# A change to a kernel

A Trainium2 kernel in raw Bass. Each change is traced through the code before it is run; then its result is given, and at the end why.

## The inputs

From the reference program:

~~~python
kernel_name = 'mk_xattn_ffn_d1_seqx_r8_ed7b4d'
~~~

The reference program's inputs, by name, type and shape:

~~~text
x: float32 [2, 512, 128]
ctx_1024: float32 [2, 32, 128]
L0_xattn_Wq: float32 [128, 128]
L0_xattn_bq: float32 [128]
L0_xattn_Wk: float32 [128, 128]
L0_xattn_bk: float32 [128]
L0_xattn_Wv: float32 [128, 128]
L0_xattn_bv: float32 [128]
L0_xattn_Wo: float32 [128, 128]
L0_xattn_bo: float32 [128]
L0_ffn_gate_weight: float32 [32, 128]
L0_ffn_e_score_correction_bias: float32 [32]
L0_ffn_experts_gate_up: float32 [32, 128, 128]
L0_ffn_experts_down: float32 [32, 128, 64]
L0_ffn_shared_gate_w: float32 [128, 128]
L0_ffn_shared_up_w: float32 [128, 128]
L0_ffn_shared_down_w: float32 [128, 128]
~~~

## The kernel

This version passes the check below. Parts that the changes do not touch are left out, as marked.

~~~python
from contextlib import ExitStack
import concourse.bass as bass
from concourse import mybir
F32 = mybir.dt.float32
F32R = mybir.dt.float32r
BF16 = mybir.dt.bfloat16
ALU = mybir.AluOpType
ACT = mybir.ActivationFunctionType
AXIS_X = mybir.AxisListType.X
P = 128
B = 2
SEQ = 512
TPB = SEQ // P
T = B * SEQ
HEADS, HD, KEYS = 16, 8, 32
HPG = P // KEYS
HG = HEADS // HPG
VE_W = HPG * HD + HPG
EXPERTS, GROUPS, TOP_GROUPS, TOP_K = 32, 8, 4, 6
EPG = EXPERTS // GROUPS
ROUTE_SCALE = 2.5
INTER = 64
PAIRS = EXPERTS // 2
W_GU, W_D = 2 * P, P
W_PAIR = W_GU + W_D
K = 6
LOOPS = (PAIRS - K - 2) // 2
WARM = 9
UNITS = B * (PAIRS + 1)
AHEAD = B * K
SPREAD_BEHIND = [(AHEAD - 3, AHEAD - 2), (AHEAD - 1, AHEAD), (AHEAD + 1, AHEAD + 2), (AHEAD + 3,)]
PARTS = 3
W_CUTS = [0, 3, K, 11, PAIRS + 1]
EPS = 1e-5
SENTINEL = -3.0e38
TAKEN = 3.0e38
SMALL = [("ctx4T", B * P), ("wk", P), ("wv", P), ("wq", P), ("wo", P), ("bq", 1), ("bk", 1),
         ("bv", P), ("bo", P), ("gate", EXPERTS), ("ebias", EXPERTS)]
def columns(names):
    at, where = 0, {}
    for name, n in names:
        where[name] = (at, at + n)
        at += n
    return where, at
SMALL_AT, SMALL_W = columns(SMALL)
def xattn_moe(nc, x_tok, small_in, weights_in, out_t):
    ctx = ExitStack()
    with ctx:
        def sb(name, shape, dt=F32):
            return ctx.enter_context(nc.sbuf_tensor(name, shape, dt))
        def sem(name):
            return ctx.enter_context(nc.semaphore(name))
# ... lines 53 to 55 left out
        def part(name):
            return small[:, SMALL_AT[name][0]:SMALL_AT[name][1]]
        eps_col = sb("eps_col", [P, 1])
        act_scratch = sb("act_scratch", [P, 1])
        warm = sb("warm", [P, SEQ], BF16)
        pool_scratch = sb("pool_scratch", [P, 1])
        ident = sb("ident", [P, P])
# ... lines 63 to 66 left out
        neg_pick_r = sb("neg_pick_r", [HEADS, HG, P], F32R)
        pick = sb("pick", [PARTS * EXPERTS, PAIRS * P], BF16)
        k_hi = sb("k_hi", [P, B * KEYS], F32R)
        k_lo = sb("k_lo", [P, B * KEYS])
# ... lines 71 to 87 left out
        smax_t = sb("smax_t", [HEADS, T], F32R)
        probs = sb("probs", [P, B, HG, SEQ])
        rden = sb("rden", [P, B * TPB, HG, HPG])
        att = sb("att", [P, T])
        att_t = sb("att_t", [P, T])
        y = sb("y", [P, T])
        stats2 = sb("stats2", [P, B * TPB, 6])
# ... lines 95 to 100 left out
        yn_lo = sb("yn_lo", [P, T], F32R)
        gate_hi = sb("gate_hi", [P, EXPERTS], F32R)
        gate_lo = sb("gate_lo", [P, EXPERTS], F32R)
        score_t = sb("score_t", [EXPERTS, T])
        sfc = sb("sfc", [P, B, TPB, EXPERTS])
        g_pad = GROUPS + TOP_GROUPS
        e_pad = EXPERTS + 8 - TOP_K
        g_max = sb("g_max", [P, B, TPB, g_pad])
        g_top = sb("g_top", [P, B, TPB, 8])
# ... lines 110 to 113 left out
        e_mark = sb("e_mark", [P, B, TPB, e_pad])
        chosen = sb("chosen", [P, B, TPB, EXPERTS])
        ch_sum = sb("ch_sum", [P, B, TPB])
        ch_sc = sb("ch_sc", [P, B, TPB])
        ch_rec = sb("ch_rec", [P, B, TPB])
        comb = sb("comb", [P, B, TPB, EXPERTS])
        comb_r1 = sb("comb_r1", [P, B, TPB, EXPERTS])
        comb3 = sb("comb3", [P, B, TPB, PARTS, EXPERTS], BF16)
        comb_t = sb("comb_t", [PARTS * EXPERTS, T], BF16)
        r_hi = [sb(f"r_hi{p}", [P, W_PAIR], F32R) for p in range(K)]
        r_lo = [sb(f"r_lo{p}", [P, W_PAIR], F32R) for p in range(K)]
        w_hi = [sb(f"w_hi{s}", [P, W_PAIR], F32R) for s in range(2)]
        w_lo = [sb(f"w_lo{s}", [P, W_PAIR], F32R) for s in range(2)]
        act_g = [sb(f"act_g{b}", [P, SEQ]) for b in range(B)]
        gu = [sb(f"gu{n}", [P, SEQ]) for n in range(AHEAD)]
        h = [sb(f"h{b}", [P, SEQ]) for b in range(B)]
        h_hi = [sb(f"h_hi{b}", [P, SEQ], F32R) for b in range(B)]
        h_lo = [sb(f"h_lo{b}", [P, SEQ], F32R) for b in range(B)]
        result = att_t
        bank = [ctx.enter_context(nc.psum_tensor(f"bank{i}", [P, SEQ], F32)) for i in range(8)]
        kv_ps = bank[6]
# ... lines 135 to 159 left out
        probs_ready = sem("probs_ready")
        att_t_ready = sem("att_t_ready")
        yn_hi_ready = sem("yn_hi_ready")
        sigmoid_ready = sem("sigmoid_ready")
        comb_t_ready = sem("comb_t_ready")
        silu_ready = sem("silu_ready")
        up_read = sem("up_read")
        h_hi_ready = sem("h_hi_ready")
        gu_hi_ready = sem("gu_hi_ready")
# ... lines 169 to 178 left out
        r_lo_ready = sem("r_lo_ready")
        att_ready = sem("att_ready")
        y_ready = sem("y_ready")
        yn_ready = sem("yn_ready")
# ... lines 183 to 196 left out
        av_done = sem("av_done")
        att_t_done = sem("att_t_done")
        proj_done = sem("proj_done")
        yn_t_done = sem("yn_t_done")
        logits_done = sem("logits_done")
        score_back = sem("score_back")
        comb_t_done = sem("comb_t_done")
        gate_done = sem("gate_done")
        up_done = sem("up_done")
        spread_done = sem("spread_done")
        down_done = sem("down_done")
        def gated_up_to(n):
            return (gu_row0_ready, n + 1) if isinstance(n, int) and n < K else (gu_ready, n - K + 1)
        def routed_up_to(n):
            return None if n in (0, K) else n if n < K else n - 1
        def tile_of(tensor, b, t, w=P):
            i = b * TPB + t
            return tensor[:, i * w:(i + 1) * w]
        def row(tensor, b):
            return tensor[:, b * SEQ:(b + 1) * SEQ]
        def keys_of(keys, b):
            return keys[:, b * KEYS:(b + 1) * KEYS].bitcast(F32).unsqueeze(1).broadcast_to([P, HEADS, KEYS])
        def router_scores(b):
            return bank[6 + b][:, SEQ // 2:SEQ // 2 + TPB * EXPERTS].rearrange("p (t e) -> p t e", t=TPB)
        def head_mask():
            return head_of_row[:].unsqueeze(2).broadcast_to([P, HEADS, KEYS])
        block = ctx.enter_context(nc.Block())
        @block.sync
        def _(sp):
            for b in range(B):
                sp.dma_start(row(x, b), x_tok[:, b * SEQ:(b + 1) * SEQ]).then_inc(x_in[b], 16)
            for n, (lo, hi) in enumerate(zip(W_CUTS, W_CUTS[1:])):
                sp.dma_start(raw_w[:, lo * W_PAIR:hi * W_PAIR],
                             weights_in[:, lo * W_PAIR:hi * W_PAIR]).then_inc(w_in[n], 16)
            for b in range(B):
                sp.wait_ge(result_ready[b], 1)
                sp.dma_start(out_t[:, b * SEQ:(b + 1) * SEQ], row(result, b)).then_inc(out_done, 16)
            sp.wait_ge(out_done, 16 * B)
        @block.gpsimd
        def _(pool):
            steps = [0]
            def step(ins):
                steps[0] += 1
                ins.then_inc(pool_step, 1)
                pool.wait_ge(pool_step, steps[0])
# ... lines 242 to 281 left out
            for b in range(B):
                pool.wait_ge(x_in[b], 16)
                nc.gpsimd.tensor_tensor(row(xb, b).rearrange("p (t f) -> p t f", t=TPB),
                                        row(x, b).rearrange("p (t f) -> p t f", t=TPB),
                                        part("bo").unsqueeze(1).broadcast_to([P, TPB, P]),
                                        ALU.add).then_inc(xb_ready, 1)
# ... lines 288 to 291 left out
            step(nc.gpsimd.memset(pick[:], 0.0))
            for k in range(PARTS):
                step(nc.gpsimd.affine_select(out=pick[:], in_=pick[:], compare_op=ALU.not_equal, fill=1.0,
                                             base=-k * EXPERTS, pattern=[[-2, PAIRS], [-1, 2], [0, INTER]],
                                             channel_multiplier=1))
            nc.gpsimd.memset(pool_scratch[:], 0.0).then_inc(pick_set, 1)
            def low_part(n, j, src=None):
                pool.wait_ge(h_hi_ready, n + 1)
                nc.gpsimd.tensor_tensor(h_lo[j][:], (src or h[j])[:], h_hi[j][:].bitcast(F32),
                                        ALU.subtract).then_inc(h_lo_ready, 1)
            def gated(n):
                pool.wait_ge(silu_ready, n + 1)
                pool.wait_ge(up_read, n + 1)
                nc.gpsimd.tensor_tensor(gu[n][:], gu[n][:], act_g[n % 2][:], ALU.mult).then_inc(gu_row0_ready, 1)
            def deviation(b):
                v = slice(b * TPB, (b + 1) * TPB)
                pool.wait_ge(var_ready, B + b + 1)
                step(nc.gpsimd.tensor_scalar(var_eps[:, v], mv2[:, v, 1], EPS, 0.0, ALU.add, ALU.add))
                nc.gpsimd.tensor_tensor(rstd2[:, v], var_eps[:, v], minus_half[:], ALU.pow).then_inc(rstd_ready, 1)
# ... lines 311 to 322 left out
            for n in range(3, B * (K + 2)):
                low_part(n, n % 2, gu[n] if n == K else None)
            with pool.Fori(0, LOOPS) as it:
                for u in range(2 * B):
# ... lines 327 to 329 left out
        def _(act):
            act.dma_start(small[:], small_in[:, :]).then_inc(small_in_s, 16)
            def deviation(n, m, b):
                act.wait_ge(var_ready, n)
                nc.scalar.activation(std[:, b * TPB:(b + 1) * TPB], m[:, b * TPB:(b + 1) * TPB, 1], ACT.Sqrt,
                                     bias=eps_col[:]).then_inc(std_ready, 1)
            def evacuate(dst, src, wait, n, ready):
                act.wait_ge(wait, n)
                nc.scalar.activation(dst, src, ACT.Copy).then_inc(ready, 1)
            def query(b):
                act.wait_ge(q_done, b + 1)
                nc.scalar.activation(row(q_hi, b), bank[2 + b][:], ACT.Identity,
                                     bias=part("bq")).then_inc(q_hi_ready, 1)
            def exps(b, g):
                act.wait_ge(score_t_done, b * HG + g + 1)
                nc.scalar.activation(probs[:, b, g], bank[4 + g % 2][:], ACT.Exp,
                                     scale=HD ** -0.5).then_inc(probs_ready, 1)
            def sigmoid(b):
                act.wait_ge(logits_done, b + 1)
                nc.scalar.activation(score_t[:, b * SEQ:(b + 1) * SEQ], bank[6 + b][0:EXPERTS, :],
                                     ACT.Sigmoid).then_inc(sigmoid_ready, 1)
            tables = [0]
            def load_table(func):
                if tables[0]:
                    act.wait_ge(table, tables[0])
                tables[0] += 1
                nc.scalar.activation(act_scratch[:], eps_col[:], func).then_inc(table, 1)
            def weights_high(dst, pair, at, n, ready):
                nc.scalar.activation(dst, raw_w[:, bass.ds(pair * W_PAIR + at, n)], ACT.Copy).then_inc(ready, 1)
            def resident_high(pair):
                if pair in W_CUTS:
                    act.wait_ge(w_in[W_CUTS.index(pair)], 16)
                weights_high(r_hi[pair][:], pair, 0, W_PAIR, r_hi_ready)
            def silu(n, b, j, first=False):
                act.wait_ge(gate_done, n + 1)
                if not first:
                    act.wait_ge(*gated_up_to(n - 2))
                nc.scalar.activation(act_g[j][:], bank[2 + b][:], ACT.Silu).then_inc(silu_ready, 1)
            def up_out(n):
                act.wait_ge(up_done, n + 1)
                nc.scalar.activation(gu[n][:], bank[4 + n % 2][:], ACT.Copy).then_inc(up_read, 1)
            def high_part(n, j, first=False, weighted=None):
                if weighted is None:
                    act.wait_ge(*gated_up_to(n))
                else:
                    act.wait_ge(h_ready, weighted)
                if not first:
                    act.wait_ge(down_done, n - 1)
                src = gu[n] if weighted is None else h[j]
                nc.scalar.activation(h_hi[j][:], src[:], ACT.Copy).then_inc(h_hi_ready, 1)
            def split_high(n):
                high_part(n, n % 2, first=n < 2, weighted=routed_up_to(n))
            act.wait_ge(eps_set, 1)
            load_table(ACT.Sqrt)
            deviation(1, mv, 0)
            act.wait_ge(kv_done, 1)
            nc.scalar.activation(k_hi[:], kv_ps[:, 0:B * KEYS], ACT.Identity, bias=part("bk")).then_inc(k_hi_ready, 1)
            evacuate(row(xn_hi, 0), bank[0][:], xn_t_done, 1, xn_hi_ready)
            deviation(2, mv, 1)
            query(0)
            load_table(ACT.Exp)
            evacuate(row(xn_hi, 1), bank[1][:], xn_t_done, 2, xn_hi_ready)
            resident_high(0)
            evacuate(row(smax_t, 0), bank[0][0:HEADS, :], smax_t_done, 1, smax_t_ready)
            query(1)
            for g in range(HG):
                exps(0, g)
            resident_high(1)
            resident_high(2)
            evacuate(row(smax_t, 1), bank[1][0:HEADS, :], smax_t_done, 2, smax_t_ready)
            exps(1, 0)
            evacuate(row(att_t, 0), bank[2][:], att_t_done, 1, att_t_ready)
            resident_high(3)
            exps(1, 1)
            exps(1, 2)
            exps(1, 3)
            load_table(ACT.Sigmoid)
            resident_high(4)
            resident_high(5)
            evacuate(row(yn_hi, 0), bank[2][:], yn_t_done, 1, yn_hi_ready)
            sigmoid(0)
            load_table(ACT.Silu)
            silu(0, 0, 0, first=True)
            evacuate(row(att_t, 1), bank[3][:], att_t_done, 2, att_t_ready)
            up_out(0)
            silu(1, 0, 1, first=True)
            up_out(1)
            silu(2, 0, 0)
            up_out(2)
            split_high(0)
            silu(3, 0, 1)
            up_out(3)
            silu(4, 0, 0)
            evacuate(row(yn_hi, 1), bank[3][:], yn_t_done, 2, yn_hi_ready)
            up_out(4)
            load_table(ACT.Sigmoid)
            evacuate(row(comb_t, 0), bank[6][:].bitcast(BF16)[0:PARTS * EXPERTS, 0:SEQ],
                     comb_t_done, 1, comb_t_ready)
            up_out(5)
            sigmoid(1)
            split_high(1)
            load_table(ACT.Silu)
            silu(5, 0, 1)
            for n in range(K, AHEAD):
                if n == AHEAD - 2:
                    act.wait_ge(w_in[W_CUTS.index(K)], 16)
                    weights_high(w_hi[K % 2][:, 0:W_GU], K, 0, W_GU, gu_hi_ready)
                    evacuate(row(comb_t, 1), bank[7][:].bitcast(BF16)[0:PARTS * EXPERTS, 0:SEQ],
                             comb_t_done, 2, comb_t_ready)
                silu(n, 1, n % 2)
                split_high(n - K + 2)
            for arrived in w_in[W_CUTS.index(K) + 1:]:
                act.wait_ge(arrived, 16)
            for n in range(AHEAD, AHEAD + 2 * B):
                pair, b = n // B, n % B
                if b == 0:
                    if pair > K:
                        act.wait_ge(up_done, n)
                    weights_high(w_hi[1 - pair % 2][:, 0:W_GU], pair + 1, 0, W_GU, gu_hi_ready)
                split_high(SPREAD_BEHIND[n - AHEAD][0] - 1)
                silu(n, b, b)
                if n < AHEAD + 3:
                    split_high(SPREAD_BEHIND[n - AHEAD][0])
                if b == 1:
                    weights_high(w_hi[pair % 2][:, W_GU:W_PAIR], pair, W_GU, W_D, d_hi_ready)
            def pair_steps(pair, slot, last=False):
                n = pair * B
                if last:
                    act.wait_ge(down_done, n - 2)
                    weights_high(w_hi[slot][:, W_GU:W_PAIR], pair, W_GU, W_D, d_hi_ready)
                else:
                    act.wait_ge(up_done, n)
                    weights_high(w_hi[1 - slot][:, 0:W_GU], pair + 1, 0, W_GU, gu_hi_ready)
                silu(n, 0, 0)
                act.wait_ge(h_ready, n - 2)
                nc.scalar.activation(h_hi[1][:], h[1][:], ACT.Copy).then_inc(h_hi_ready, 1)
                silu(n + 1, 1, 1)
                if not last:
                    weights_high(w_hi[slot][:, W_GU:W_PAIR], pair, W_GU, W_D, d_hi_ready)
                high_part(n, 0, weighted=n - 1)
            with act.Fori(0, LOOPS) as it:
                for s in range(2):
                    pair_steps(it * 2 + (K + 2 + s), (K + 2 + s) % 2)
            pair_steps(PAIRS, PAIRS % 2, last=True)
            high_part(UNITS - 1, 1, weighted=UNITS - 2)
            act.wait_ge(down_done, UNITS)
            nc.scalar.activation(row(result, 1), bank[1][:], ACT.Copy).then_inc(result_ready[1], 1)
        @block.vector
        def _(dve):
            steps = [0]
            def mark(ins):
                steps[0] += 1
                ins.then_inc(vec_step, 1)
            def settle():
                dve.wait_ge(vec_step, steps[0])
            def step(ins):
                mark(ins)
                settle()
            def moments(src, st, out, b):
                for t in range(TPB):
                    mark(nc.vector.bn_stats(st[:, b * TPB + t], tile_of(src, b, t)))
                settle()
                for t in range(TPB):
                    last = nc.vector.bn_aggr(out[:, b * TPB + t], st[:, b * TPB + t])
                last.then_inc(var_ready, 1)
            def scaled(src, m, r, out, b, ready):
                for t in range(TPB):
                    i = b * TPB + t
                    nc.vector.tensor_scalar(tile_of(out, b, t), tile_of(src, b, t), m[:, i, 0:1], r[:, i:i + 1],
                                            ALU.subtract, ALU.mult).then_inc(ready, 1)
            def normalise(src, m, r, out, b, n, ready):
                v = slice(b * TPB, (b + 1) * TPB)
                dve.wait_ge(std_ready, n)
                step(nc.vector.reciprocal(r[:, v], std[:, v]))
                scaled(src, m, r, out, b, ready)
            def normalise_again(b):
                dve.wait_ge(rstd_ready, b + 1)
                scaled(y, mv2, rstd2, yn, b, yn_ready)
            def low_of(lo, hi, src, b, hi_ready, ready):
                dve.wait_ge(hi_ready, b + 1)
                nc.vector.tensor_tensor(row(lo, b), src[:], row(hi, b).bitcast(F32), ALU.subtract).then_inc(ready, 1)
            def query_low(b):
                dve.wait_ge(q_hi_ready, b + 1)
                nc.vector.scalar_tensor_tensor(row(q_lo, b), bank[2 + b][:], part("bq"), row(q_hi, b).bitcast(F32),
                                               ALU.add, ALU.subtract).then_inc(q_lo_ready, 1)
            def score_max(b, t):
                i = b * TPB + t
                dve.wait_ge(score_done, i + 1)
                nc.vector.tensor_reduce(out=smax[:, i], in_=bank[6 + t % 2][:].rearrange("p (h k) -> p h k", k=KEYS),
                                        op=ALU.max, axis=AXIS_X).then_inc(smax_ready, 1)
            def attended(b, half):
                where = bank[b] if half else bank[2 + b]
                i = b * TPB + 2 * half
                dve.wait_ge(av_done, i + 2)
                sums = where[:, 0:2 * HG * VE_W].rearrange("p (g c) -> p g c", c=VE_W)
                dens = rden[:, i:i + 2].rearrange("p t g h -> p (t g) h")
                step(nc.vector.reciprocal(dens, sums[:, :, HPG * HD:VE_W]))
                nc.vector.tensor_tensor(
                    att[:, i * P:(i + 2) * P].rearrange("p (g h d) -> p g h d", h=HPG, d=HD),
                    sums[:, :, 0:HPG * HD].rearrange("p g (h d) -> p g h d", d=HD),
                    dens.unsqueeze(3).broadcast_to([P, 2 * HG, HPG, HD]), ALU.mult).then_inc(att_ready, 1)
            def residual(b):
                dve.wait_ge(proj_done, b + 1)
                dve.wait_ge(xb_ready, b + 1)
                nc.vector.tensor_tensor(row(y, b), bank[b][:], row(xb, b), ALU.add).then_inc(y_ready, 1)
                dve.wait_ge(y_ready, b + 1)
                moments(y, stats2, mv2, b)
            def route_groups(b):
                dve.wait_ge(score_back, b + 1)
                step(nc.vector.tensor_tensor(sfc[:, b], router_scores(b),
                                             part("ebias").unsqueeze(1).broadcast_to([P, TPB, EXPERTS]), ALU.add))
                step(nc.vector.tensor_reduce(out=g_max[:, b, :, 0:GROUPS],
                                             in_=sfc[:, b].rearrange("p t (g e) -> p t g e", e=EPG),
                                             op=ALU.max, axis=AXIS_X))
                for t in range(TPB):
                    mark(nc.vector.max(g_top[:, b, t], g_max[:, b, t, 0:GROUPS]))
                settle()
                step(nc.vector.memset(g_top[:, b, :, TOP_GROUPS:8], SENTINEL))
                for t in range(TPB):
                    mark(nc.vector.match_replace(out=g_mark[:, b, t], in_to_replace=g_top[:, b, t],
                                                 in_values=g_max[:, b, t], imm_value=TAKEN))
            def route_experts(b):
                settle()
                step(nc.vector.tensor_scalar(g_sel[:, b], g_mark[:, b, :, 0:GROUPS], TAKEN, None, ALU.is_equal))
                step(nc.vector.tensor_tensor(
                    masked[:, b, :, 0:EXPERTS].rearrange("p t (g e) -> p t g e", e=EPG),
                    sfc[:, b].rearrange("p t (g e) -> p t g e", e=EPG),
                    g_sel[:, b].unsqueeze(3).broadcast_to([P, TPB, GROUPS, EPG]), ALU.mult))
                for t in range(TPB):
                    mark(nc.vector.max(e_top[:, b, t], masked[:, b, t, 0:EXPERTS]))
                settle()
                step(nc.vector.memset(e_top[:, b, :, TOP_K:8], SENTINEL))
                for t in range(TPB):
                    mark(nc.vector.match_replace(out=e_mark[:, b, t], in_to_replace=e_top[:, b, t],
                                                 in_values=masked[:, b, t], imm_value=TAKEN))
            def route_weights(b):
                settle()
                step(nc.vector.scalar_tensor_tensor(chosen[:, b], e_mark[:, b, :, 0:EXPERTS], TAKEN, router_scores(b),
                                                    ALU.is_equal, ALU.mult))
                step(nc.vector.tensor_reduce(out=ch_sum[:, b], in_=chosen[:, b], op=ALU.add, axis=AXIS_X))
                step(nc.vector.tensor_scalar(ch_sc[:, b], ch_sum[:, b], 1e-20, 1.0 / ROUTE_SCALE, ALU.add, ALU.mult))
                step(nc.vector.reciprocal(ch_rec[:, b], ch_sc[:, b]))
                mark(nc.vector.tensor_tensor(comb[:, b], chosen[:, b],
                                             ch_rec[:, b].unsqueeze(2).broadcast_to([P, TPB, EXPERTS]), ALU.mult))
            def route_parts(b):
                settle()
                step(nc.vector.tensor_copy(comb3[:, b, :, 0], comb[:, b]))
                step(nc.vector.tensor_tensor(comb_r1[:, b], comb[:, b], comb3[:, b, :, 0], ALU.subtract))
                step(nc.vector.tensor_copy(comb3[:, b, :, 1], comb_r1[:, b]))
                nc.vector.tensor_tensor(comb3[:, b, :, 2], comb_r1[:, b], comb3[:, b, :, 1],
                                        ALU.subtract).then_inc(comb3_ready, 1)
            def weights_low(dst, hi, pair, at, n, hi_ready, count, ready):
                dve.wait_ge(hi_ready, count)
                nc.vector.tensor_tensor(dst, raw_w[:, bass.ds(pair * W_PAIR + at, n)], hi.bitcast(F32),
                                        ALU.subtract).then_inc(ready, 1)
            def resident_low(pair):
                if pair in W_CUTS:
                    dve.wait_ge(w_in[W_CUTS.index(pair)], 16)
                weights_low(r_lo[pair][:], r_hi[pair][:], pair, 0, W_PAIR, r_hi_ready, pair + 1, r_lo_ready)
            def gated(n, b, j, at, free=None, count=0):
                dve.wait_ge(silu_ready, n + 1)
                dve.wait_ge(up_done, n + 1)
                if free is not None:
                    dve.wait_ge(free, count)
                nc.vector.tensor_tensor(gu[at][:], bank[4 + b][:], act_g[j][:], ALU.mult).then_inc(gu_ready, 1)
            def gated_ahead(n):
                gated(n, 0 if n < K else 1, n % 2, n)
            def weighted(n, b, j, at, routed, first=False):
                dve.wait_ge(spread_done, routed)
                dve.wait_ge(*gated_up_to(n))
                if not first:
                    dve.wait_ge(h_lo_ready, n - 1)
                nc.vector.tensor_tensor(h[j][:], bank[6 + b][:], gu[at][:], ALU.mult).then_inc(h_ready, 1)
            def down_low(pair, slot):
                weights_low(w_lo[slot][:, W_GU:W_PAIR], w_hi[slot][:, W_GU:W_PAIR], pair, W_GU, W_D,
                            d_hi_ready, pair - K + 1, d_lo_ready)
            def weighted_early(n):
                if n < AHEAD:
                    weighted(n, 0 if n < K else 1, n % 2, n, routed_up_to(n), first=n < 2)
                else:
                    weighted(n, n % B, n % 2, n - AHEAD, routed_up_to(n))
            dve.wait_ge(x_in[0], 16)
            moments(x, stats, mv, 0)
            dve.wait_ge(small_in_s, 16)
            mark(nc.vector.tensor_copy(wq_hi[:], part("wq")))
            mark(nc.vector.tensor_copy(gate_hi[:], part("gate")))
            normalise(x, mv, rstd, xn, 0, 1, xn_ready)
            nc.vector.tensor_tensor(wq_lo[:], part("wq"), wq_hi[:].bitcast(F32), ALU.subtract).then_inc(small_hi_ready, 1)
            dve.wait_ge(x_in[1], 16)
            moments(x, stats, mv, 1)
            low_of(xn_lo, xn_hi, bank[0], 0, xn_hi_ready, xn_lo_ready)
            dve.wait_ge(k_hi_ready, 1)
            nc.vector.scalar_tensor_tensor(k_lo[:], kv_ps[:, 0:B * KEYS], part("bk"), k_hi[:].bitcast(F32),
                                           ALU.add, ALU.subtract).then_inc(kv_read, 1)
            nc.vector.tensor_tensor(v_rep[:], kv_ps[:, P:P + B * P].rearrange("p (b f) -> p b f", b=B),
                                    part("bv").unsqueeze(1).broadcast_to([P, B, P]), ALU.add).then_inc(kv_read, 1)
            normalise(x, mv, rstd, xn, 1, 2, xn_ready)
            for t in range(TPB):
                score_max(0, t)
            low_of(xn_lo, xn_hi, bank[1], 1, xn_hi_ready, xn_lo_ready)
            query_low(0)
            nc.vector.tensor_tensor(gate_lo[:], part("gate"), gate_hi[:].bitcast(F32),
                                    ALU.subtract).then_inc(small_hi_ready, 1)
            resident_low(0)
            score_max(1, 0)
            score_max(1, 1)
            query_low(1)
            score_max(1, 2)
            score_max(1, 3)
            resident_low(1)
            attended(0, 0)
            resident_low(2)
            attended(0, 1)
            resident_low(3)
            residual(0)
            normalise_again(0)
            attended(1, 0)
            low_of(yn_lo, yn_hi, bank[2], 0, yn_hi_ready, yn_lo_ready)
            resident_low(4)
            resident_low(5)
            attended(1, 1)
            dve.wait_ge(pads_set, 2)
            route_groups(0)
            route_experts(0)
            residual(1)
            route_weights(0)
            normalise_again(1)
            route_parts(0)
            low_of(yn_lo, yn_hi, bank[3], 1, yn_hi_ready, yn_lo_ready)
            weighted_early(1)
            route_groups(1)
            weighted_early(2)
            weighted_early(3)
            gated_ahead(6)
            route_experts(1)
            gated_ahead(7)
            weighted_early(4)
            route_weights(1)
            gated_ahead(8)
            weighted_early(5)
            route_parts(1)
            gated_ahead(9)
            dve.wait_ge(w_in[W_CUTS.index(K)], 16)
            weights_low(w_lo[K % 2][:, 0:W_GU], w_hi[K % 2][:, 0:W_GU], K, 0, W_GU, gu_hi_ready, 1, gu_lo_ready)
            gated_ahead(10)
            weighted_early(7)
            gated_ahead(11)
            weighted_early(8)
            for arrived in w_in[W_CUTS.index(K) + 1:]:
                dve.wait_ge(arrived, 16)
            for n in range(AHEAD, AHEAD + 2 * B):
                pair, b = n // B, n % B
                if b == 0:
                    weights_low(w_lo[1 - pair % 2][:, 0:W_GU], w_hi[1 - pair % 2][:, 0:W_GU], pair + 1, 0, W_GU,
                                gu_hi_ready, pair - K + 2, gu_lo_ready)
                early = [m for m in SPREAD_BEHIND[n - AHEAD][:1] if m < n]
                for m in early:
                    weighted_early(m)
                if n == AHEAD:
                    gated(n, b, b, 0, h_lo_ready, 1)
                else:
                    gated(n, b, b, n - AHEAD, h_ready, n - AHEAD)
                if b == 1:
                    down_low(pair, pair % 2)
                for m in SPREAD_BEHIND[n - AHEAD][len(early):]:
                    weighted_early(m)
            def pair_steps(pair, slot, last=False):
                n = pair * B
                if last:
                    down_low(pair, slot)
                else:
                    weights_low(w_lo[1 - slot][:, 0:W_GU], w_hi[1 - slot][:, 0:W_GU], pair + 1, 0, W_GU,
                                gu_hi_ready, pair - K + 2, gu_lo_ready)
                gated(n, 0, 0, 0, h_ready, n - 3)
                weighted(n, 0, 0, 0, n - 1)
                gated(n + 1, 1, 1, 1, h_ready, n - 2)
                if not last:
                    down_low(pair, slot)
                weighted(n + 1, 1, 1, 1, n)
# ... lines 709 to 714 left out
            dve.wait_ge(down_done, UNITS - 1)
            nc.vector.tensor_copy(row(result, 0), bank[0][:]).then_inc(result_ready[0], 1)
        @block.tensor
        def _(pe):
            def wide(out, lhs_t, rhs, low=None, start=True, stop=True):
                nc.tensor.matmul(out, lhs_t[0], rhs[0], start=start, stop=False)
                nc.tensor.matmul(out, lhs_t[1], rhs[0], start=False, stop=False)
                if low:
                    pe.wait_ge(*low)
                return nc.tensor.matmul(out, lhs_t[0], rhs[1], start=False, stop=stop)
            def turn_tiles(where, src, b, ready, count, done, per_tile=0):
                for t in range(TPB):
                    if per_tile or t == 0:
                        pe.wait_ge(ready, count + per_tile * t)
                    last = nc.tensor.transpose(where[:, t * P:(t + 1) * P], tile_of(src, b, t), ident[:])
                last.then_inc(done, 1)
            def query(b):
                pe.wait_ge(xn_hi_ready, b + 1)
                wide(bank[2 + b][:], (wq_hi[:], wq_lo[:]), (row(xn_hi, b), row(xn_lo, b)),
                     low=(xn_lo_ready, b + 1)).then_inc(q_done, 1)
            def scores(b, t):
                i = b * TPB + t
                if t == 0:
                    pe.wait_ge(q_hi_ready, b + 1)
                    pe.wait_ge(kblk_hi_ready, b + 1)
                if i == 0:
                    pe.wait_ge(kv_read, 2)
                if i >= 2:
                    pe.wait_ge(smax_ready, i - 1)
                nc.tensor.matmul(bank[6 + t % 2][:], tile_of(q_hi, b, t), kblk_hi[:, b].rearrange("p h k -> p (h k)"),
                                 start=True, stop=True).then_inc(score_done, 1)
            def turn_max(b):
                pe.wait_ge(xn_lo_ready, b + 1)
                for t in range(TPB):
                    i = b * TPB + t
                    pe.wait_ge(smax_ready, i + 1)
                    last = nc.tensor.transpose(bank[b][0:HEADS, t * P:(t + 1) * P], smax[:, i], ident[:])
                last.then_inc(smax_t_done, 1)
            def shifted_scores(b, g):
                if g == 0:
                    pe.wait_ge(kblk_lo_ready, b + 1)
                if b * HG + g >= 2:
                    pe.wait_ge(probs_ready, b * HG + g - 1)
                hs = slice(g * HPG, (g + 1) * HPG)
                k_h = kblk_hi[:, b, hs].rearrange("p h k -> p (h k)")
                k_l = kblk_lo[:, b, hs].rearrange("p h k -> p (h k)")
                wide(bank[4 + g % 2][:], (k_h, k_l), (row(q_hi, b), row(q_lo, b)),
                     low=(q_lo_ready, b + 1) if g == 0 else None, stop=False)
                if g == 0:
                    pe.wait_ge(smax_t_ready, b + 1)
                nc.tensor.matmul(bank[4 + g % 2][:], neg_pick_r[:, g], row(smax_t, b),
                                 start=False, stop=True).then_inc(score_t_done, 1)
            def head_sums(b, t):
                if t == 0:
                    pe.wait_ge(vext_ready, 2 * (b + 1))
                    pe.wait_ge(probs_ready, (b + 1) * HG)
                where = bank[2 + b] if t < 2 else bank[b]
                for g in range(HG):
                    at = (t % 2 * HG + g) * VE_W
                    last = nc.tensor.matmul(where[:, at:at + VE_W], probs[:, b, g, t * P:(t + 1) * P],
                                            v_ext[:, b, g], start=True, stop=True)
                last.then_inc(av_done, 1)
            def project(b):
                pe.wait_ge(att_t_ready, b + 1)
                for t in range(TPB):
                    last = nc.tensor.matmul(bank[b][:, t * P:(t + 1) * P], tile_of(att_t, b, t), part("wo"),
                                            start=True, stop=True)
                last.then_inc(proj_done, 1)
            def logits(b):
                pe.wait_ge(yn_hi_ready, b + 1)
                wide(bank[6 + b][0:EXPERTS, :], (gate_hi[:], gate_lo[:]), (row(yn_hi, b), row(yn_lo, b)),
                     low=(yn_lo_ready, b + 1)).then_inc(logits_done, 1)
            def turn_scores(b):
                pe.wait_ge(sigmoid_ready, b + 1)
                for t in range(TPB):
                    last = nc.tensor.transpose(router_scores(b)[:, t], tile_of(score_t, b, t), ident[0:EXPERTS, 0:EXPERTS])
                last.then_inc(score_back, 1)
            def turn_weights(b):
                pe.wait_ge(comb3_ready, b + 1)
                for t in range(TPB):
                    last = nc.tensor.transpose(
                        bank[6 + b][:].bitcast(BF16)[0:PARTS * EXPERTS, t * P:(t + 1) * P],
                        comb3[:, b, t].rearrange("p k e -> p (k e)"), ident_bf[:])
                last.then_inc(comb_t_done, 1)
            def gate(b, hi, lo):
                w = slice(0, P)
                wide(bank[2 + b][:], (hi[:, w], lo[:, w]), (row(yn_hi, b), row(yn_lo, b))).then_inc(gate_done, 1)
            def up(b, hi, lo, where):
                w = slice(P, 2 * P)
                wide(where[:], (hi[:, w], lo[:, w]), (row(yn_hi, b), row(yn_lo, b))).then_inc(up_done, 1)
            def gate_up_ahead(n):
                b, hi, lo = n // K, r_hi[n % K], r_lo[n % K]
                if n < K:
                    pe.wait_ge(r_lo_ready, n + 1)
                if n % K:
                    pe.wait_ge(silu_ready, n)
                gate(b, hi, lo)
                if n > K:
                    pe.wait_ge(gu_ready, n - K)
                elif n >= 2:
                    pe.wait_ge(up_read, min(n - 1, K))
                up(b, hi, lo, bank[4 + n % 2 if n < K else 5])
            def spread(b, pair, before=None):
                if before is not None:
                    pe.wait_ge(h_ready, before)
                nc.tensor.matmul(bank[6 + b][:], pick[:, bass.ds((pair - 1) * P, P)], row(comb_t, b),
                                 start=True, stop=True).then_inc(spread_done, 1)
            def spread_early(n):
                if n < AHEAD:
                    before = n - 1 if n % K > 1 else None
                    spread(n // K, n % K, routed_up_to(before) if before else None)
                else:
                    before = n - B if n >= AHEAD + B else (K - 1, AHEAD - 1)[n % B]
                    spread(n % B, n // B, routed_up_to(before))
            def down_early(n):
                if n < AHEAD:
                    down(n, n // K, n % 2, r_hi[n % K], r_lo[n % K])
                else:
                    down(n, n % B, n % 2, w_hi[n // B % 2], w_lo[n // B % 2])
            def inject(b):
                pe.wait_ge(y_ready, b + 1)
                for t in range(TPB):
                    nc.tensor.matmul(bank[b][:, t * P:(t + 1) * P], tile_of(y, b, t), ident[:],
                                     start=t == 0, stop=False)
            def down(n, b, j, hi, lo, stop=False, last=False):
                w = slice(W_GU, W_PAIR)
                pe.wait_ge(h_hi_ready, n + 1)
                wide(bank[b][:], (hi[:, w], lo[:, w]), (h_hi[j][:], h_lo[j][:]),
                     low=(last_lo_ready, 1) if last else (h_lo_ready, n + 1), start=False, stop=stop).then_inc(down_done, 1)
            def keep_warm(where, n):
                for _ in range(n):
                    nc.tensor.matmul(where[:], warm[:, 0:P], warm[:], start=True, stop=True)
            pe.wait_ge(warm_set, 1)
            keep_warm(bank[7], WARM)
            pe.wait_ge(small_in_s, 16)
            ctx_t = part("ctx4T").rearrange("p (b r k) -> p b r k", b=B, r=HPG)
            nc.tensor.matmul(kv_ps[:, 0:B * KEYS], part("wk"), ctx_t[:, :, 0, :], start=True, stop=True)
            for b in range(B):
                last = nc.tensor.matmul(kv_ps[:, P + b * P:P + (b + 1) * P], part("ctx4T")[:, b * P:(b + 1) * P],
                                        part("wv"), start=True, stop=True)
            last.then_inc(kv_done, 1)
            pe.wait_ge(ident_set, 1)
            turn_tiles(bank[0], xn, 0, xn_ready, 1, xn_t_done, per_tile=1)
            pe.wait_ge(small_hi_ready, 1)
            query(0)
            turn_tiles(bank[1], xn, 1, xn_ready, TPB + 1, xn_t_done, per_tile=1)
            for t in range(TPB):
                scores(0, t)
                keep_warm(bank[4], 2)
            turn_max(0)
            query(1)
            pe.wait_ge(neg_pick_set, 1)
            for g in range(HG):
                shifted_scores(0, g)
                scores(1, g)
            keep_warm(bank[2], 2)
            head_sums(0, 0)
            head_sums(0, 1)
            keep_warm(bank[0], 2)
            turn_max(1)
            head_sums(0, 2)
            head_sums(0, 3)
            shifted_scores(1, 0)
            turn_tiles(bank[2], att, 0, att_ready, 2, att_t_done)
            shifted_scores(1, 1)
            project(0)
            shifted_scores(1, 2)
            shifted_scores(1, 3)
            inject(0)
            head_sums(1, 0)
            head_sums(1, 1)
            turn_tiles(bank[2], yn, 0, yn_ready, 1, yn_t_done, per_tile=1)
            head_sums(1, 2)
            keep_warm(bank[7], 4)
            pe.wait_ge(small_hi_ready, 2)
            logits(0)
            head_sums(1, 3)
            turn_scores(0)
            gate_up_ahead(0)
            turn_tiles(bank[3], att, 1, att_ready, 3 + 1, att_t_done)
            gate_up_ahead(1)
            project(1)
            gate_up_ahead(2)
            inject(1)
            gate_up_ahead(3)
            gate_up_ahead(4)
            turn_tiles(bank[3], yn, 1, yn_ready, 2 * TPB, yn_t_done)
            pe.wait_ge(ident_set, 2)
            turn_weights(0)
            gate_up_ahead(5)
            logits(1)
            pe.wait_ge(pick_set, 1)
            pe.wait_ge(comb_t_ready, 1)
            spread_early(1)
            down_early(0)
            turn_scores(1)
            for n in range(K, AHEAD):
                if n - K + 2 < K:
                    spread_early(n - K + 2)
                if n == AHEAD - 2:
                    turn_weights(1)
                gate_up_ahead(n)
                down_early(n - K + 1)
                if n == AHEAD - 2:
                    pe.wait_ge(comb_t_ready, 2)
                if n >= AHEAD - 2:
                    spread_early(n - 3)
            for n in range(AHEAD, AHEAD + 2 * B):
                pair, b = n // B, n % B
                if b == 0:
                    pe.wait_ge(gu_lo_ready, pair - K + 1)
                before = n - B if n >= AHEAD + B else (K - 1, AHEAD - 1)[b]
                first, *second = SPREAD_BEHIND[n - AHEAD]
                pe.wait_ge(silu_ready, before + 1)
                gate(b, w_hi[pair % 2], w_lo[pair % 2])
                if first >= AHEAD + 2:
                    pe.wait_ge(d_lo_ready, 1)
                down_early(first - 2)
                spread_early(first)
                if before < K:
                    pe.wait_ge(up_read, K)
                else:
                    pe.wait_ge(gu_ready, before - K + 1)
                up(b, w_hi[pair % 2], w_lo[pair % 2], bank[4 + b])
                for m in second:
                    if m == AHEAD + 2:
                        pe.wait_ge(d_lo_ready, 1)
                    down_early(m - 2)
                    spread_early(m)
            def pair_steps(pair, slot):
                pe.wait_ge(gu_lo_ready, pair - K + 1)
                for b in range(B):
                    n = pair * B + b
                    pe.wait_ge(silu_ready, n - 1)
                    gate(b, w_hi[slot], w_lo[slot])
                    pe.wait_ge(gu_ready, n - 1 - K)
                    up(b, w_hi[slot], w_lo[slot], bank[4 + b])
                    spread(b, pair, n - 3)
                    if b == 0:
                        pe.wait_ge(d_lo_ready, pair - K)
                    down(n - 2, b, b, w_hi[1 - slot], w_lo[1 - slot])
            with pe.Fori(0, LOOPS) as it:
                for s in range(2):
                    pair_steps(it * 2 + (K + 2 + s), (K + 2 + s) % 2)
            pair_steps(PAIRS, PAIRS % 2)
            pe.wait_ge(d_lo_ready, PAIRS - K + 1)
            down(UNITS - 2, 0, 0, w_hi[PAIRS % 2], w_lo[PAIRS % 2], stop=True)
            down(UNITS - 1, 1, 1, w_hi[PAIRS % 2], w_lo[PAIRS % 2], stop=True, last=True)
def kernel(**inputs):
    import numpy as _np
    import concourse.bacc as _bacc
    from concourse import mybir as _mybir
    from concourse.bass_utils import run_bass_kernel_spmd as _run
    a = {k.removeprefix("L0_"): _np.asarray(v) for k, v in inputs.items()}
    x_tok = a["x"].reshape(B * TPB, P, P).transpose(1, 0, 2).reshape(P, T)
    ctx_t = a["ctx_1024"].transpose(2, 0, 1)
    over = lambda v: _np.broadcast_to(v[None, :], (P, v.shape[0]))
    small = {
        "ctx4T": _np.broadcast_to(ctx_t[:, :, None, :], (P, B, HPG, KEYS)).reshape(P, B * P),
        "wk": a["xattn_Wk"], "wv": a["xattn_Wv"], "wq": a["xattn_Wq"], "wo": a["xattn_Wo"],
        "bq": a["xattn_bq"][:, None], "bk": a["xattn_bk"][:, None],
        "bv": over(a["xattn_bv"]), "bo": over(a["xattn_bo"]),
        "gate": a["ffn_gate_weight"].T, "ebias": over(a["ffn_e_score_correction_bias"]),
    }
# ... lines 979 to 989 left out
    aps = [nc.dram_tensor(f"{k}_dram", v.shape, _mybir.dt.from_np(v.dtype), kind="ExternalInput").ap()
           for k, v in arrays.items()]
    out_t = nc.dram_tensor("out_t_dram", (P, T), _mybir.dt.float32, kind="ExternalOutput").ap()
    xattn_moe(nc, *aps, out_t)
    r = _run(nc, [{f"{k}_dram": v for k, v in arrays.items()}], core_ids=[0])
    return r.results[0]["out_t_dram"].T.reshape(B, SEQ, P)
~~~

## The check

Each version is built for the chip and then run in the instruction-level simulator with its race detector on. The run must end, and the outputs must be finite and agree with the reference within bounds. A version can fail by a data race, a semaphore race, a deadlock, NaN or inf, wrong values, a read of memory that it has not written, or a refusal by the build. The simulator fills memory that was never written with NaN and refuses most reads of bytes that still belong to an earlier tile. The race detector takes semaphore waits and drains, with what follows from them, as order. Queue order serves between TensorE's matmuls and transposes, except in the row-tile case below; on another engine it does not order a compute instruction's write after an earlier compute instruction's read, whatever the distance. It also counts as data races, when nothing orders them, two engines on one PSUM bank and 32-partition quadrant, reads included; two matmuls from different row tiles of one tiling mode into one bank and quadrant; and two Pool instructions in which different Q7 cores both read or both write the same 16 partitions, the cores being counted from each operand's start partition. A wait on an engine's compute instruction covers its earlier compute instructions. Most reads of SBUF or PSUM bytes last written under another tensor's name are refused, padding included.

## Change 1, to the kernel above

~~~diff
--- before.py
+++ after.py
@@ -397,8 +397,8 @@
             resident_high(1)
             resident_high(2)
             evacuate(row(smax_t, 1), bank[1][0:HEADS, :], smax_t_done, 2, smax_t_ready)
+            evacuate(row(att_t, 0), bank[2][:], att_t_done, 1, att_t_ready)
             exps(1, 0)
-            evacuate(row(att_t, 0), bank[2][:], att_t_done, 1, att_t_ready)
             resident_high(3)
             exps(1, 1)
             exps(1, 2)
@@ -421,22 +421,22 @@
             up_out(3)
             silu(4, 0, 0)
             evacuate(row(yn_hi, 1), bank[3][:], yn_t_done, 2, yn_hi_ready)
+            evacuate(row(comb_t, 0), bank[6][:].bitcast(BF16)[0:PARTS * EXPERTS, 0:SEQ],
+                     comb_t_done, 1, comb_t_ready)
             up_out(4)
             load_table(ACT.Sigmoid)
-            evacuate(row(comb_t, 0), bank[6][:].bitcast(BF16)[0:PARTS * EXPERTS, 0:SEQ],
-                     comb_t_done, 1, comb_t_ready)
+            sigmoid(1)
             up_out(5)
-            sigmoid(1)
             split_high(1)
             load_table(ACT.Silu)
             silu(5, 0, 1)
             for n in range(K, AHEAD):
+                silu(n, 1, n % 2)
                 if n == AHEAD - 2:
                     act.wait_ge(w_in[W_CUTS.index(K)], 16)
                     weights_high(w_hi[K % 2][:, 0:W_GU], K, 0, W_GU, gu_hi_ready)
                     evacuate(row(comb_t, 1), bank[7][:].bitcast(BF16)[0:PARTS * EXPERTS, 0:SEQ],
                              comb_t_done, 2, comb_t_ready)
-                silu(n, 1, n % 2)
                 split_high(n - K + 2)
             for arrived in w_in[W_CUTS.index(K) + 1:]:
                 act.wait_ge(arrived, 16)
@@ -640,8 +640,8 @@
             attended(0, 0)
             resident_low(2)
             attended(0, 1)
+            residual(0)
             resident_low(3)
-            residual(0)
             normalise_again(0)
             attended(1, 0)
             low_of(yn_lo, yn_hi, bank[2], 0, yn_hi_ready, yn_lo_ready)
@@ -659,13 +659,13 @@
             weighted_early(1)
             route_groups(1)
             weighted_early(2)
+            gated_ahead(6)
             weighted_early(3)
-            gated_ahead(6)
             route_experts(1)
             gated_ahead(7)
             weighted_early(4)
+            gated_ahead(8)
             route_weights(1)
-            gated_ahead(8)
             weighted_early(5)
             route_parts(1)
             gated_ahead(9)
@@ -855,12 +855,16 @@
             last.then_inc(kv_done, 1)
             pe.wait_ge(ident_set, 1)
             turn_tiles(bank[0], xn, 0, xn_ready, 1, xn_t_done, per_tile=1)
+            keep_warm(bank[4], 2)
             pe.wait_ge(small_hi_ready, 1)
             query(0)
+            keep_warm(bank[4], 2)
+            scores(0, 0)
+            scores(0, 1)
             turn_tiles(bank[1], xn, 1, xn_ready, TPB + 1, xn_t_done, per_tile=1)
-            for t in range(TPB):
-                scores(0, t)
-                keep_warm(bank[4], 2)
+            scores(0, 2)
+            scores(0, 3)
+            keep_warm(bank[4], 2)
             turn_max(0)
             query(1)
             pe.wait_ge(neg_pick_set, 1)
@@ -871,11 +875,11 @@
             head_sums(0, 0)
             head_sums(0, 1)
             keep_warm(bank[0], 2)
-            turn_max(1)
             head_sums(0, 2)
             head_sums(0, 3)
+            turn_max(1)
+            turn_tiles(bank[2], att, 0, att_ready, 2, att_t_done)
             shifted_scores(1, 0)
-            turn_tiles(bank[2], att, 0, att_ready, 2, att_t_done)
             shifted_scores(1, 1)
             project(0)
             shifted_scores(1, 2)
@@ -885,7 +889,7 @@
             head_sums(1, 1)
             turn_tiles(bank[2], yn, 0, yn_ready, 1, yn_t_done, per_tile=1)
             head_sums(1, 2)
-            keep_warm(bank[7], 4)
+            keep_warm(bank[7], 2)
             pe.wait_ge(small_hi_ready, 2)
             logits(0)
             head_sums(1, 3)
@@ -911,9 +915,9 @@
             for n in range(K, AHEAD):
                 if n - K + 2 < K:
                     spread_early(n - K + 2)
+                gate_up_ahead(n)
                 if n == AHEAD - 2:
                     turn_weights(1)
-                gate_up_ahead(n)
                 down_early(n - K + 1)
                 if n == AHEAD - 2:
                     pe.wait_ge(comb_t_ready, 2)
@@ -927,20 +931,20 @@
                 first, *second = SPREAD_BEHIND[n - AHEAD]
                 pe.wait_ge(silu_ready, before + 1)
                 gate(b, w_hi[pair % 2], w_lo[pair % 2])
+                spread_early(first)
                 if first >= AHEAD + 2:
                     pe.wait_ge(d_lo_ready, 1)
                 down_early(first - 2)
-                spread_early(first)
                 if before < K:
                     pe.wait_ge(up_read, K)
                 else:
                     pe.wait_ge(gu_ready, before - K + 1)
                 up(b, w_hi[pair % 2], w_lo[pair % 2], bank[4 + b])
                 for m in second:
+                    spread_early(m)
                     if m == AHEAD + 2:
                         pe.wait_ge(d_lo_ready, 1)
                     down_early(m - 2)
-                    spread_early(m)
             def pair_steps(pair, slot):
                 pe.wait_ge(gu_lo_ready, pair - K + 1)
                 for b in range(B):
~~~

### Trace

1. Hunks in order.
   - ACT: `evacuate(row(att_t, 0), ...)` goes before `exps(1, 0)` (banks 2, 4; att_t_ready).
   - ACT: the comb_t 0 evacuation goes before `up_out(4)`, and `sigmoid(1)` before `up_out(5)` (banks 6, 4, 7, 5).
   - ACT: in the ahead loop `silu(n)` goes before the n=10 block.
   - DVE: `residual(0)` goes before `resident_low(3)`.
   - DVE: `gated_ahead(6)` goes before `weighted_early(3)`, and `gated_ahead(8)` before `route_weights(1)`.
   - PE: warm matmuls move in bank 4; `scores(0, 0..1)` go before the xn 1 turn.
   - PE: `turn_max(1)` goes after `head_sums(0, 3)`; the att 0 turn goes before `shifted_scores(1, 0)`.
   - PE: bank 7 warm count goes from 4 to 2; `turn_weights(1)` goes after `gate_up_ahead(10)`; `spread_early` goes before `down_early`.

2. Early scores: can `scores(0, 0)` overwrite kv_ps (bank 6) too soon? `pe.wait_ge(kv_read, 2)` follows both DVE reads, and DVE waited `k_hi_ready` first, so ACT's read is covered. Is there a cycle? q_hi_ready needs ACT's `deviation(2, mv, 1)`, hence DVE moments, none of which needs xn_t_done 2. DVE normalises xn 1 before `score_max(0, 0)`, so xn_ready 5..8 arrives. `scores(0, 2)` waits for smax_ready 1, and `scores(0, 3)` for 2. The kblk_hi builder is left out. Bank 4 has no reader before `exps`, whose PE group starts afresh. Closed.

3. Does the attention reorder deadlock? `turn_max(1)` needs smax_ready 8 and xn_lo_ready 2, both earlier in DVE order than `attended(0, 0)`. ACT then emits smax_t 1 and waits for att_t_done 1. The att turn needs att_ready 2; DVE reaches it after `resident_low(2)`, which needs r_hi_ready 3, issued earlier on ACT. `shifted_scores(1, 0)` then finds smax_t_ready 2 and probs_ready 3. No cycle.

4. Banks there: the att turn writes bank 2 after att_ready 2, covering DVE's read by `attended(0, 0)`; `project(0)` writes bank 0 after the same wait covered `attended(0, 1)`. `residual(0)` needs proj_done 1, reached after `shifted_scores(1, 1)` with probs_ready 4, already due. `resident_low(3)` afterwards needs r_hi_ready 4, after `exps(1, 0)`. Both clear.

5. comb_t before `up_out(4)`: PE reaches `turn_weights(0)` after `up(4)`, which waits for up_read 3, and yn 1. Could Pool's `gated(4)`, now later, block comb3 or ident_bf? rstd_ready 2 is already needed by the yn 1 evacuation above; route_parts(0) then uses DVE only; the pick code precedes the gating helpers. The line raising ident_set to 2 is left out. `logits(1)` needs `gate_up_ahead(5)`, i.e. silu_ready 5 and up_read 4, not up_read 6. So `sigmoid(1)` is reachable.

6. Bank 5: `up(6)` waits only `up_read` 5, though `up_out(5)` is the sixth. Does that expose its read? silu_ready 6 comes from `silu(5)`, still later on ACT than `up_out(5)`, and waiting on it covers earlier ACT work.

7. DVE swaps. `gated_ahead(6)` needs silu_ready 7 and up_done 7; PE's trip n=6 needs h_ready 1, not weighted 3. Trip 7 needs h_ready 2 for `spread_early(3)`, then gu_ready 1. `gated_ahead(8)` needs up_done 9: trip 8 needs h_ready 3 and gu_ready 2, both earlier. `route_weights` still settles the marks.

8. Trip n=10: PE `gate_up_ahead(10)` needs silu_ready 10 and gu_ready 4 (`gated_ahead(9)`). ACT `silu(10)` needs gate_done 11 and gu_ready 3, then evacuates comb_t at comb_t_done 2. PE's `down_early(5)` needs h_hi_ready 6, produced in ACT trip 9. `pe.wait_ge(comb_t_ready, 2)` precedes the bank 7 spread. DVE's gu_hi_ready 1 follows `silu(10)`, with no dependence back. Trip 11 needs gu_ready 5 from `gated_ahead(10)`, which can run.

9. Spread before down: could spread need something only that down permits? n=12: `spread_early(9)` needs h_ready 7 (weighted 8); `spread_early(10)` needs weighted 9, which waits spread_done 8 and h_lo_ready 8. That low part follows high part 7, needing down_done 6, already issued. n=13: `spread_early(11)` needs weighted 10, hence low part 8, needing down_done 7; `down_early(7)` preceded it. n=14: `spread_early(14)` needs h_ready 11 (weighted 12), hence low part 10 and down_done 9. n=15: `spread_early(15)` needs weighted 13, low part 11, down_done 10. All issued.

10. Bank and weight hazards there: the same h_ready count orders DVE's bank 6/7 read before each new spread. `d_lo_ready` still precedes `down_early(12)` and `down_early(13)`. The order within spread_done and within down_done is unchanged, so counts keep their meaning. In banks 0/1 the accumulation order is kept; the Trainium skill's PSUM page says `first_mm` clears only its own bank's bits, so spreads in banks 6/7 cannot disturb those sums.

11. Forecast: a pass. The riskiest new order is spread 10 ahead of down 8, closed by `dve.wait_ge(h_lo_ready, n - 1)` needing only low part 7. The left-out Pool lines leave slight doubt.

Verdict before the run: it passes the check (chance of passing: 92 in 100).

### Result

The version failed with a data race.

~~~text
PsumBankConflict: PSUM bank conflict (core 0): PE WRITE(bank5) and the earlier Activation READ(bank5) both use PSUM bank 5, partitions 0-31, and nothing orders them: the earlier instruction is Activation instruction #48 and engine PE is only synchronized with Activation instructions through #47.
Prior Instruction I-304 : ACT Activation wait:S[up_done]>=6 out=[dt.float32@gu5_set:[[512, 128], [1, 512]]] in=[dt.float32@bank5_set:[[512, 128], [1, 512]], 0, 1, 0] func=ActivationFunctionType.Copy  update:S[up_read]++1
Current Instruction I-1296 :  PE Matmult wait:S[up_read]>=5 out=[dt.float32@bank5_set:[[512, 128], [1, 512]]] in=[dt.float32r@yn_hi_set+512:[[1024, 128], [1, 512]], dt.float32r@r_hi0_set+128:[[384, 128], [1, 128]]] start_tensor_calc=True stop_tensor_calc=False tile_size=(128, 128) tile_position=(0, 0) 
~~~

## Trying a fix

PE's write is `up(6)` into bank 5 (`r_hi0`, `yn_hi` second row); its printed wait is `up_read` 5. The earlier read is ACT's `up_out(5)`, waiting `up_done` 6 and making `up_read` 6. Both `up(5)` and `up(6)` use bank 5, so `min(n - 1, K)` is one short at n = 6. Trace step 6 borrows `silu_ready` 6, but `if n % K` skips that wait at n = 6. Before the change `up_out(5)` preceded `sigmoid(1)`, so `turn_scores(1)`, waiting `sigmoid_ready` 2, covered it. Placing `sigmoid(1)` first removed that cover: likely it is #47, the read #48. The repair must order `up(6)` after `up_out(5)`. Waiting for `up_read` 6 does so and keeps the new ACT order. `up(7)` waits `gu_ready` 1 and `up(12)` waits `up_read` K, so both are sound.

~~~diff
--- before.py
+++ after.py
@@ -813,5 +813,5 @@
                     pe.wait_ge(gu_ready, n - K)
                 elif n >= 2:
-                    pe.wait_ge(up_read, min(n - 1, K))
+                    pe.wait_ge(up_read, n if n == K else n - 1)
                 up(b, hi, lo, bank[4 + n % 2 if n < K else 5])
             def spread(b, pair, before=None):
~~~

`up_read` 6 comes from `up_out(5)` itself, so bank 5 is free when `up(6)` starts; n = 2 to 5 keep their counts. No cycle arises: `up_out(5)` needs `up_done` 6 and, ahead of it on ACT, `logits(1)`, both issued on PE before the ahead loop. Recounting the other moved lines finds explicit waits for their banks. The remaining risk is the left-out Pool lines and a fault hidden behind this one. Chance of passing: 90 in 100.

The patched version passed the check.

The pass confirms that waiting for `up_read` 6 at n = 6 is enough here; the patched version was not run on a chip. The patch cures the fault: `up(6)` now waits for the instruction that reads its bank, and n = 2 to 5 keep their counts. It keeps every move of the change and gives up only the overlap of `up(6)` with `up_out(5)`, which was the race. The printed lines show no other place to mend.

## Why change 1 failed

By the check's rule two engines may touch one PSUM bank and quadrant only when something orders them, and a wait on a compute instruction covers that instruction and that engine's earlier compute instructions, with what follows from their own waits, but no later instruction. Until the change, the `sigmoid_ready` wait gave that order by position alone.

A chip is exposed too. The Trainium skill's PSUM page says such a meeting raises `PSUM_COLLISION`, with wrong data for the reader; a write that came first would destroy up 5. Whether the timing would overlap was not run.

The trace in hindsight. Step 6 asked the right question and closed it falsely: "silu_ready 6 comes from `silu(5)`, still later on ACT than `up_out(5)`, and waiting on it covers earlier ACT work." It assumed that PE takes this wait at n = 6, without putting the index into the guard.

PE's other late waits would have shown the gap: `down_early(0)` needs `h_hi_ready` 1, from `split_high(0)`, and `h_lo_ready` 1, from Pool's `low_part(0)`; `spread_early(2)` needs only `h_ready` 1. None is shown to follow `up_out(5)`: Pool's lines around `low_part(0)` are left out, but the message says that PE is synchronized with ACT only through #47, so they do not carry that read either.

Step 5 settled that `sigmoid(1)` was reachable but did not ask which earlier ACT read its semaphore had been covering. Step 11 therefore ranked the wrong access as the riskiest. The remaining counts checked, in steps 7 to 9, hold, and the patched version passed with those moves in place.

To carry over. When an instruction moves ahead of another on its engine, list which earlier reads and writes its semaphore was covering for other engines. For each such access, evaluate the consumer's own waits with the loop index put in, conditional guards included.
